# A change to a kernel

A Trainium2 kernel in raw Bass. Each change is traced through the code before it is run; then its result is given, and at the end why.

## The inputs

From the reference program:

~~~python
kernel_name = 'mk_perceiver_d4_seqx_r4_e7b688'
~~~

The reference program's inputs, by name, type and shape:

~~~text
x: float32 [32, 32, 256]
ctx_1024: float32 [32, 257, 256]
mask_BxS2_ff1: float32 [32, 257]
L0_xattn_wq: float32 [256, 256]
L0_xattn_wk: float32 [256, 256]
L0_xattn_wv: float32 [256, 256]
L0_xattn_ln_gamma: float32 [256]
L0_xattn_ln_beta: float32 [256]
L0_xattn_dense_w: float32 [256, 256]
L0_xattn_dense_b: float32 [256]
L0_attn_W_Q: float32 [256, 256]
L0_attn_W_K: float32 [256, 256]
L0_attn_W_V: float32 [256, 256]
L0_attn_W_O: float32 [256, 256]
L0_ffn_scale: float32 [256]
L0_ffn_centroids: float32 [8, 256]
L0_ffn_up_w: float32 [8, 256, 1024]
L0_ffn_down_w: float32 [8, 512, 256]
L1_xattn_ln_g: float32 [256]
L1_xattn_ln_b: float32 [256]
L1_xattn_cln_g: float32 [256]
L1_xattn_cln_b: float32 [256]
L1_xattn_Wq: float32 [256, 1024]
L1_xattn_Wkv: float32 [256, 128]
L1_xattn_Wo: float32 [1024, 256]
L1_xattn_Wff1: float32 [256, 2048]
L1_xattn_Wff2: float32 [1024, 256]
L1_attn_W_attn: float32 [1536, 256]
L1_attn_W_proj: float32 [256, 1024]
L1_ffn_gate_w: float32 [8, 256]
L1_ffn_gate_b: float32 [8]
L1_ffn_w1: float32 [8, 256, 1024]
L1_ffn_b1: float32 [8, 1024]
L1_ffn_w3: float32 [8, 256, 1024]
L1_ffn_b3: float32 [8, 1024]
L1_ffn_w2: float32 [8, 512, 256]
L1_ffn_b2: float32 [8, 256]
L1_ffn_sw1: float32 [256, 1024]
L1_ffn_sb1: float32 [1024]
L1_ffn_sw3: float32 [256, 1024]
L1_ffn_sb3: float32 [1024]
L1_ffn_sw2: float32 [512, 256]
L1_ffn_sb2: float32 [256]
L2_xattn_Wq: float32 [256, 256]
L2_xattn_bq: float32 [256]
L2_xattn_Wk: float32 [256, 256]
L2_xattn_bk: float32 [256]
L2_xattn_Wv: float32 [256, 256]
L2_xattn_bv: float32 [256]
L2_xattn_Wo: float32 [256, 256]
L2_xattn_bo: float32 [256]
L2_attn_w_q: float32 [256, 256]
L2_attn_w_k: float32 [256, 64]
L2_attn_w_v: float32 [256, 64]
L2_attn_w_o: float32 [256, 256]
L2_ffn_gate_w: float32 [8, 256]
L2_ffn_expert_w: float32 [8, 256, 256]
L3_xattn_Wq: float32 [256, 512]
L3_xattn_Wkv: float32 [256, 1024]
L3_xattn_Wout: float32 [512, 256]
L3_xattn_gm: float32 [256]
L3_xattn_bm: float32 [256]
L3_xattn_gl: float32 [256]
L3_xattn_bl: float32 [256]
L3_attn_Wq: float32 [256, 256]
L3_attn_Wk: float32 [256, 256]
L3_attn_Wv: float32 [256, 256]
L3_attn_gq: float32 [16]
L3_attn_gk: float32 [16]
L3_attn_Wo: float32 [256, 256]
L3_attn_bo: float32 [256]
L3_attn_ln_w: float32 [256]
L3_attn_ln_b: float32 [256]
L3_ffn_Wg: float32 [256, 6]
L3_ffn_bg: float32 [6]
L3_ffn_W1: float32 [6, 256, 512]
L3_ffn_b1: float32 [6, 512]
L3_ffn_W2: float32 [6, 512, 256]
L3_ffn_b2: float32 [6, 256]
~~~

## The kernel

This version passes the check below. Parts that the changes do not touch are left out, as marked.

~~~python
from contextlib import ExitStack
import concourse.bass as bass
import numpy as np
from concourse import mybir
F32 = mybir.dt.float32
ALU = mybir.AluOpType
ACT = mybir.ActivationFunctionType
AX = mybir.AxisListType
P = 128
B, S, D = 32, 32, 256
CTX = 257
NT = B * S // P
C = D // P
# ... lines 14 to 22 left out
        self.H = self.sb("H", [P, NT, D])
        self.HT = self.sb("HT", [P, C, NT * P])
        self.weights = [self.sb("weights0", [P, 6400]), self.sb("weights1", [P, 10880])]
        self.ident = self.sb("ident", [P, P])
# ... lines 27 to 35 left out
        self.PS = es.enter_context(nc.psum_tensor("PS", [P, 8, 512], F32))
        self.consts_in = self.sem("consts_in")
# ... lines 38 to 46 left out
    def sb(self, name, shape, es=None):
        return (es or self.es).enter_context(self.nc.sbuf_tensor(name, shape, F32))
    def sem(self, name):
        self.sems.append(self.nc.alloc_semaphore(name=name))
        return self.sems[-1]
# ... lines 52 to 84 left out
        self.sem, self.n, self.i = core.sem(name), 0, None
# ... lines 86 to 100 left out
        self.core = core
# ... lines 102 to 125 left out
        self.core = core
# ... lines 127 to 135 left out
        for half in range(2):
# ... lines 137 to 142 left out
    def scalar(self, act, dst, scale=None, bias=None):
        c, nc, n = self.core, self.core.nc, self.uses["act"]
        self.uses["act"] += 1
        for half in range(2):
# ... lines 147 to 155 left out
    def vector(self, dve, dst, scale=None, bias=None):
        c, nc, n = self.core, self.core.nc, self.uses["dve"]
        self.uses["dve"] += 1
        for half in range(2):
# ... lines 160 to 171 left out
def bcast(ap, axis, n):
    shape = list(ap.shape)
    shape.insert(axis, n)
    return ap.unsqueeze(axis).to_broadcast(shape)
class SelfAttention:
    def __init__(self, core, es, name, kind, scale):
        self.core, self.name, self.kind, self.scale = core, name, kind, scale
        sb = lambda n, shape: core.sb(f"{name}_{n}", shape, es)
        sem = lambda n: core.sem(f"{name}_{n}")
        self.Q, self.K, self.V = (sb(n, [P, NT, D]) for n in "QKV")
        self.QT, self.KT = (sb(n, [P, C, NT * P]) for n in ("QT", "KT"))
        self.spread = [sb(f"spread{i}", [P, C, TB, 8, S]) for i in range(2)]
        self.scores = [sb(f"scores{i}", [P, 16, S]) for i in range(2)]
        self.probs = [sb(f"probs{i}", [P, 16, S]) for i in range(2)]
        self.probsT = [sb(f"probsT{i}", [P, 16, S]) for i in range(2)]
        self.top = [sb(f"top{i}", [P, 16]) for i in range(2)]
        self.factor = sb("factor", [P, NT, 16])
        self.qk_done, self.v_done = sem("qk_done"), sem("v_done")
        self.qk_copied, self.v_copied = sem("qk_copied"), sem("v_copied")
# ... lines 191 to 197 left out
        nc, PS = self.core.nc, self.core.PS
# ... lines 199 to 210 left out
        nc, PS = self.core.nc, self.core.PS
# ... lines 212 to 216 left out
        nc, PS = self.core.nc, self.core.PS
# ... lines 218 to 234 left out
        nc, PS = self.core.nc, self.core.PS
# ... lines 236 to 258 left out
        nc, PS = self.core.nc, self.core.PS
# ... lines 260 to 279 left out
        nc, PS, step = self.core.nc, self.core.PS, self.core.dve_step
# ... lines 281 to 316 left out
        nc, PS = self.core.nc, self.core.PS
# ... lines 318 to 325 left out
    def output_vector(self, dve, bias=None):
        nc, PS, X = self.core.nc, self.core.PS, self.core.X
# ... lines 328 to 344 left out
def at_least(eng, sem, value):
    if not isinstance(value, int) or value > 0:
        eng.wait_ge(sem, value)
class Experts:
    def __init__(self, core, es, name, layer, kind, n, width):
        self.core, self.name, self.kind, self.n, self.layer, self.width = core, name, kind, n, layer, width
        sb = lambda x, shape: core.sb(f"{name}_{x}", shape, es)
        sem = lambda x: core.sem(f"{name}_{x}")
        self.pairs = 2 if kind == "swiglu" else 1
        self.per_half = 4 * self.pairs
        self.hidden = [sb(f"hidden{i}", [P, 4, 512]) for i in range(2)]
        self.side = [sb(f"side{i}", [P, 512]) for i in range(2)]
# ... lines 357 to 361 left out
        self.up_done, self.side_done = sem("up_done"), sem("side_done")
        self.hidden_done, self.down_done, self.summed = sem("hidden_done"), sem("down_done"), sem("summed")
# ... lines 364 to 424 left out
        nc, PS, w = self.core.nc, self.core.PS, self.slots[slot]
# ... lines 426 to 443 left out
        nc, PS = self.core.nc, self.core.PS
# ... lines 445 to 455 left out
    def step_scalar(self, e, slot):
        nc, PS, act, w = self.core.nc, self.core.PS, self.act, self.slots[slot]
        for u in range(2 * self.per_half):
# ... lines 459 to 464 left out
            elif self.kind == "gelu":
                if u % self.per_half == 0:
                    at_least(act, self.down_done, e * 8 + (4 * half - 4))
                nc.scalar.activation(self.hidden[half][:, m, :], PS[:, bank, :], ACT.Gelu,
                                     bias=w["b1"][:, m:m + 1]).then_inc(self.hidden_done, 1)
            else:
# ... lines 471 to 474 left out
                if pair == 0:
# ... lines 476 to 478 left out
                    nc.scalar.activation(self.sigmoid[u // 2 % 2][:], self.gated[u // 2 % 2][:], ACT.Sigmoid,
                                         scale=1.702).then_inc(self.sigmoid_done, 1)
# ... lines 481 to 491 left out
    def units(self, e, slot, half):
        nc, PS, dve, w, step = self.core.nc, self.core.PS, self.dve, self.slots[slot], self.core.dve_step
# ... lines 494 to 519 left out
        nc, PS, dve = self.core.nc, self.core.PS, self.dve
# ... lines 521 to 537 left out
    nc, PS, n = core.nc, core.PS, wg.shape[2]
# ... lines 539 to 544 left out
        self.core, self.n = core, n
        self.gateT = core.sb(f"{name}_gateT", [n, NT * P], es)
        self.flipped, self.copied, self.done, self.added = (core.sem(f"{name}_bias_{x}") for x in ("flipped", "copied", "done", "added"))
    def tensor(self, pe, gate, gate_done, b2):
        nc, PS = self.core.nc, self.core.PS
# ... lines 550 to 560 left out
        nc, PS, X = self.core.nc, self.core.PS, self.core.X
# ... lines 562 to 566 left out
def exists(b):
    return not isinstance(b, int) or b < B
# ... lines 569 to 583 left out
        self.core = core
# ... lines 585 to 652 left out
def l0_cross(core, load_next):
    nc, PS, norm, flip, dve_step = core.nc, core.PS, core.norm, core.flip, core.dve_step
# ... lines 655 to 665 left out
    with ExitStack() as es:
        sb = lambda name, shape: core.sb("l0x_" + name, shape, es)
        ctxT = [sb(f"ctxT{i}", [P, C, CTX]) for i in range(2)]
# ... lines 669 to 820 left out
        def _(dve):
# ... lines 822 to 845 left out
            def keys_values(k_rows, v_rows, psum, scale, em_cols):
                n = psum.shape[1]
                for h in range(n):
                    nc.vector.tensor_scalar(scale[:, 2 * h + 1:2 * h + 2], scale[:, 2 * h + 1:2 * h + 2],
                                            em_cols[:, h, 1:2], None, ALU.mult)
                    last = nc.vector.scalar_tensor_tensor(k_rows[:, h, :], psum[:, h, 0, :], scale[:, 2 * h:2 * h + 1],
                                                          gamma[0:psum.shape[0], :], ALU.mult, ALU.mult)
                dve_step(dve, last)
                for h in range(n):
                    nc.vector.scalar_tensor_tensor(v_rows[:, h, :, 0:P], psum[:, h, 1, :].rearrange("p (c d) -> p c d", c=C),
                                                   scale[:, 2 * h + 1:2 * h + 2],
                                                   gamma[0:psum.shape[0], :].rearrange("p (c d) -> p c d", c=C), ALU.mult, ALU.mult)
                    nc.vector.tensor_copy(v_rows[:, h, :, P:RW], bcast(em_cols[:, h, :], 1, C))
                dve_step(dve, nc.vector.tensor_tensor(k_rows, k_rows, bcast(beta[0:psum.shape[0], :], 1, n), ALU.add))
                return nc.vector.tensor_scalar(k_rows, k_rows, 0.0, 1e-6, ALU.max, ALU.add)
# ... lines 861 to 869 left out
            def prepare(b, j):
                dve.wait_ge(std_done, b + 2)
                dve_step(dve, nc.vector.reciprocal(rstd[j][:], std[j][:]))
                nc.vector.tensor_scalar(vr_one[j][:], vr_left[:], core.ident[0:B, bass.ds(b, 1)], None, ALU.mult)
                keys_values(kp[j][:], vr[j][:], PS[:, 2 * j:2 * j + 2, :].rearrange("p t (k d) -> p t k d", k=2), rstd[j][:],
                            em[:, b, :, :]).then_inc(kv_ready, 1)
# ... lines 876 to 913 left out
def l0_self(core, load_next):
# ... lines 915 to 918 left out
    with ExitStack() as es:
# ... lines 920 to 927 left out
        def _(pe):
            pe.wait_ge(core.consts_in, 16)
# ... lines 930 to 969 left out
def l0_feed_forward(core, load_next):
    nc, PS, norm, flip, dve_step = core.nc, core.PS, core.norm, core.flip, core.dve_step
    E = EXPERTS[2][0]
    w = core.arena(2)
    cent, scale, number = w.take(C, E), w.take(C), w.take(E)
    with ExitStack() as es:
        ex = Experts(core, es, "l0f", 2, "glu", *EXPERTS[2])
        sb = lambda n, shape: core.sb("l0f_" + n, shape, es)
# ... lines 978 to 991 left out
        def _(pe):
            pe.wait_ge(core.consts_in, 16)
# ... lines 994 to 996 left out
            for t in range(NT):
                for c in range(C):
                    tok = slice(t * P, (t + 1) * P)
# ... lines 1000 to 1006 left out
        def _(act):
# ... lines 1008 to 1013 left out
            nc.scalar.activation(size[:], size[:], ACT.Sqrt, bias=core.eps6, scale=1.0 / D).then_inc(rooted, 1)
            act.wait_ge(core.weights_in[2], 16)
            flip.scalar(act, XT, scale)
            ex.scalar(act)
        @block.vector
        def _(dve):
# ... lines 1020 to 1030 left out
            flip.vector(dve, XT, scale)
# ... lines 1032 to 1041 left out
def l1_cross(core, load_next):
    nc, PS, norm, flip, dve_step, cn = core.nc, core.PS, core.norm, core.flip, core.dve_step, core.ctx_norm
    HB = 8
    DH = 64
    w = core.arena(3)
    wq, wkv, wo = w.take(C, HB * P), w.take(C, 3 * DH), w.take(HB, D)
    ff1, ff2 = w.take(C, 2 * HB * P), w.take(HB, D)
    ln_g, ln_b, cln_g, cln_b = w.take(C), w.take(C), w.take(C), w.take(C)
    scale = DH ** -0.5
    U = 4
    with ExitStack() as es:
        sb = lambda n, shape: core.sb("l1x_" + n, shape, es)
        two = lambda n, shape: [sb(f"{n}{i}", shape) for i in range(2)]
# ... lines 1055 to 1070 stand in the diff
        pv_done, out_copied, out_done = sem("pv_done"), sem("out_copied"), sem("out_done")
        block = es.enter_context(nc.Block())
        @block.sync
# ... lines 1074 to 1079 stand in the diff
                    sp.dma_start(ctx[j][:], core.dram["ctx"][2 * i + (j + 2), 0:2 * P, :].rearrange("(h p) d -> p h d", p=P)).then_inc(cn.slot_in[j], 16)
# ... lines 1081 to 1094 stand in the diff
            pe.wait_ge(core.weights_in[3], 16)
            flip.tensor(pe, core.H, normed_done, 0)
            flip.ready(pe, "pe")
            for n in range(2 * HB):
                o, half = n // 2, n % 2
# ... lines 1100 to 1105 left out
            for n in range(2 * HB):
                m, half = n // 2, n % 2
                if n >= 2:
                    pe.wait_ge(hidden_done, n - 1)
                for g in range(2):
                    for c in range(C):
                        done = nc.tensor.matmul(PS[:, 2 * (n % 2) + g, :], ff1[:, c, (g * HB + m) * P:(g * HB + m + 1) * P],
                                                core.HT[:, c, half * 512:(half + 1) * 512], start=(c == 0), stop=(c == 1))
                done.then_inc(up_done, 1)
            pe.wait_ge(hidden_done, 2 * HB)
            pe.wait_ge(q_copied, 2 * HB)
            for t in range(NT):
                if t >= 3:
                    pe.wait_ge(ff_added, t - 2)
                for m in range(HB):
                    done = nc.tensor.matmul(PS[:, 4 + t % 3, 0:D], hidden[:, m, t * P:(t + 1) * P], ff2[:, m, :], start=(m == 0), stop=(m == HB - 1))
# ... lines 1122 to 1198 stand in the diff
                                            wo[:, m, :], start=(m == 0), stop=(m == HB - 1))
                if t % 2:
                    done.then_inc(out_done, 1)
        @block.scalar
        def _(act):
# ... lines 1204 to 1208 left out
            for n in range(2 * HB):
                o, half = n // 2, n % 2
                act.wait_ge(q_done, n + 1)
                nc.scalar.copy(QT[:, o, half * 512:(half + 1) * 512], PS[:, 4 + n % 4, :]).then_inc(q_copied, 1)
            for n in range(2 * HB):
# ... lines 1214 to 1228 stand in the diff
                    done = nc.scalar.activation(probs[j][:, u, :], PS[:, u, 0:CTX], ACT.Exp, bias=top[j][:, u:u + 1], scale=scale,
                                                accum_out=total[j][:, u:u + 1])
# ... lines 1231 to 1253 stand in the diff
            over_batches(act, first, turn, last)
        @block.vector
        def _(dve):
            dve.wait_ge(core.x_in, 16)
            norm.vector(dve, core.X, core.H, rows_done)
            dve.wait_ge(rows_done, NT)
            norm.vector(dve, core.H, core.H, normed_done)
            dve.wait_ge(core.weights_in[3], 16)
            flip.vector(dve, core.HT, ln_g, ln_b)
            if not cn.computed:
                cn.vector_stats(dve, ctx)
# ... lines 1265 to 1271 stand in the diff
            if not cn.computed:
                cn.vector_finish(dve)
            for c in range(C):
                done = nc.vector.tensor_scalar(last_cols[:, c, :], cn.lastT[:, c, :], cln_g[:, c:c + 1], cln_b[:, c:c + 1], ALU.mult, ALU.add)
# ... lines 1276 to 1294 stand in the diff
                nc.vector.tensor_scalar(top[j][:], top[j][:], -scale, None, ALU.mult).then_inc(top_done, 1)
            def weights(b, j):
                dve.wait_ge(exps_done, b + 1)
                dve_step(dve, nc.vector.reciprocal(total[j][:], total[j][:]))
                for u in range(U):
                    done = nc.vector.tensor_scalar(probs[j][:, u, :], probs[j][:, u, :], total[j][:, u:u + 1], None, ALU.mult)
# ... lines 1301 to 1326 stand in the diff
            for n in range(NT // 2):
                dve.wait_ge(out_done, n + 1)
                x = core.X[:, 2 * n:2 * n + 2, :]
                nc.vector.tensor_tensor(x, PS[:, 4 + n, :].rearrange("p (t d) -> p t d", t=2), x, ALU.add)
        cn.loads, cn.computed = cn.loads + B // 2 * (1 if cn.computed else 2), True
def l1_self(core, load_next):
    nc, PS, norm, flip, dve_step = core.nc, core.PS, core.norm, core.flip, core.dve_step
    SETS, HEADS, DH = 4, 16, D // 16
    QB = SETS * C
# ... lines 1336 to 1339 left out
    scale = DH ** -0.5
    with ExitStack() as es:
        sb = lambda n, shape: core.sb("l1a_" + n, shape, es)
        two = lambda n, shape: [sb(f"{n}{i}", shape) for i in range(2)]
        sem = lambda n: core.sem("l1a_" + n)
        QT, KT = sb("QT", [P, QB, NT * P]), sb("KT", [P, C, NT * P])
        V = sb("V", [P, NT, HEADS // 2, 2, 2, DH])
        spread = two("spread", [P, C, TB, 8, S])
        scores, probsT = two("scores", [P, HEADS, S]), two("probsT", [P, HEADS, SETS, S])
        probs = [sb(f"probs{i}", [P, HEADS, S]) for i in range(3)]
        top, total = two("top", [P, HEADS]), two("total", [P, HEADS])
        rowsT = sb("rowsT", [P, C, SETS, TB, S])
        rows_done, zeros_set, qk_done, v_done = sem("rows_done"), sem("zeros_set"), sem("qk_done"), sem("v_done")
        qk_act, qk_dve, v_copied = sem("qk_act"), sem("qk_dve"), sem("v_copied")
# ... lines 1354 to 1361 left out
        def _(pool):
            nc.gpsimd.memset(V[:], 0.0).then_inc(zeros_set, 1)
# ... lines 1364 to 1375 left out
            for n in range(UNITS):
                pool.wait_ge(total_done, n + 1)
                p = probs[n % 3][:]
# ... lines 1379 to 1382 left out
        def _(pe):
            pe.wait_ge(core.consts_in, 16)
# ... lines 1385 to 1387 left out
            for n in range(C + QB):
                weight, at = (wk, n * P) if n < C else (wq, (n - C) * P)
# ... lines 1390 to 1396 left out
            for t in range(NT):
# ... lines 1398 to 1400 left out
                if t % 2:
                    done.then_inc(v_done, 1)
            pe.wait_ge(v_copied, NT // 2)
# ... lines 1404 to 1447 left out
        def _(act):
# ... lines 1449 to 1451 left out
            for n in range(C + QB):
                act.wait_ge(qk_done, 2 * n + 1)
                dst = KT[:, n, :] if n < C else QT[:, n - C, :]
                nc.scalar.copy(dst[:, 0:512], PS[:, 4 + 2 * (n % 2), :]).then_inc(qk_act, 1)
            for n in range(UNITS + SETS):
                t, g = n // SETS, n % SETS
                if n < UNITS:
# ... lines 1459 to 1461 left out
                    nc.scalar.activation(probs[n % 3][:], scores[n % 2][:], ACT.Exp, scale=scale).then_inc(exps_done, 1)
# ... lines 1463 to 1469 left out
        def _(dve):
# ... lines 1471 to 1478 left out
            for j in range(NT // 2):
                dve.wait_ge(v_done, j + 1)
# ... lines 1481 to 1483 left out
                done.then_inc(v_copied, 1)
# ... lines 1485 to 1488 left out
            for n in range(UNITS + SETS + 2):
# ... lines 1490 to 1507 left out
                if 2 <= n <= UNITS + 1:
# ... lines 1509 to 1512 left out
                    nc.vector.transpose(probsT[m // SETS % 2][:, :, m % SETS, :], probs[m % 3][:]).then_inc(probsT_done, 1)
# ... lines 1514 to 1521 left out
def l1_feed_forward(core, load_next):
    nc, PS, norm, flip, dve_step = core.nc, core.PS, core.norm, core.flip, core.dve_step
    E = EXPERTS[5][0] - 1
    w = core.arena(5)
    wg, bg, b2, number = w.take(C, E), w.take(E), w.take(D), w.take(E)
    with ExitStack() as es:
        ex = Experts(core, es, "l1f", 5, "swiglu", *EXPERTS[5])
        bias = OutputBias(core, es, "l1f", E + 1)
        sb = lambda n, shape: core.sb("l1f_" + n, shape, es)
# ... lines 1531 to 1541 left out
        def _(pe):
            pe.wait_ge(core.consts_in, 16)
# ... lines 1544 to 1547 left out
            bias.tensor(pe, gate, weighed, b2)
# ... lines 1549 to 1558 left out
        def _(dve):
# ... lines 1560 to 1579 left out
            bias.vector(dve)
            ex.vector(dve, core.X, gate)
def l2_cross(core, load_next):
    nc, PS, norm, flip, dve_step = core.nc, core.PS, core.norm, core.flip, core.dve_step
# ... lines 1584 to 1589 left out
    scale = 16.0 ** -0.5
    U = 4
    with ExitStack() as es:
        sb = lambda n, shape: core.sb("l2x_" + n, shape, es)
        two = lambda n, shape: [sb(f"{n}{i}", shape) for i in range(2)]
        sem = lambda n: core.sem("l2x_" + n)
        QT, AT = sb("QT", [P, C, NT * P]), sb("AT", [P, C, NT * P])
        ctxT, spread, kT = two("ctxT", [P, C, CTX]), two("spread", [P, C, 8, S]), two("kT", [P, C, CTX])
        V, V_last = two("V", [P, 2, D]), two("V_last", [U, U, 64])
        last_rows, V_last_all = sb("last_rows", [B, D]), sb("V_last_all", [U, B, U, 64])
        probs, probsT, probsT_last = two("probs", [P, U, CTX]), two("probsT", [P, 2, U * P]), two("probsT_last", [U, P])
        top, total, own_out = two("top", [P, U]), two("total", [P, U]), sb("own_out", [P, C, 4, S])
        rows_done, q_done, q_copied = sem("rows_done"), sem("q_done"), sem("q_copied")
        ctx_in = [sem("ctx_in0"), sem("ctx_in1")]
        spread_done, k_done, v_done, k_copied, v_copied = (sem(n) for n in ("spread_done", "k_done", "v_done", "k_copied", "v_copied"))
# ... lines 1605 to 1611 stand in the diff
        @block.sync
        def _(sp):
            for j in range(2):
                sp.dma_start(ctxT[j][:], core.dram["ctxT"][j]).then_inc(ctx_in[j], 16)
            load_next(sp)
            sp.wait_ge(last_rows_done, 1)
            sp.dma_start(last_v_dram, last_rows[:]).then_inc(last_stored, 16)
            sp.wait_ge(last_stored, 16)
            sp.wait_ge(zeros_set, 1)
            for u in range(U):
                sp.dma_start(V_last_all[u:u + 1, :, u, :], last_v_dram[:, u * 64:(u + 1) * 64].unsqueeze(0)).then_inc(last_placed, 16)
            with sp.Fori(0, B // 2 - 1) as i:
                for j in range(2):
                    sp.wait_ge(k_done, 2 * i + (j + 1))
                    sp.dma_start(ctxT[j][:], core.dram["ctxT"][2 * i + (j + 2)]).then_inc(ctx_in[j], 16)
        @block.gpsimd
        def _(pool):
            nc.gpsimd.memset(V_last_all[:], 0.0).then_inc(zeros_set, 1)
            pool.wait_ge(core.weights_in[6], 16)
            pool.wait_ge(q_copied, 4)
            def prepare(b, j):
                at_least(pool, sim_done, b - 1)
                for c in range(C):
                    last = nc.gpsimd.tensor_tensor(spread[j][:, c], bcast(QT[:, c, bass.ds(b * S, S)], 1, 8), bcast(head_of, 2, S), ALU.mult)
                last.then_inc(spread_done, 1)
                at_least(pool, pv_done, b - 1)
                nc.gpsimd.tensor_copy(V_last[j][:].unsqueeze(1), V_last_all[:, bass.ds(b, 1), :, :]).then_inc(V_last_done, 1)
            pool.wait_ge(last_placed, 16 * U)
            prepare(0, 0)
            prepare(1, 1)
            with pool.Fori(0, B // 2 - 1) as i:
                for j in range(2):
                    prepare(2 * i + (j + 2), j)
        @block.tensor
        def _(pe):
            pe.wait_ge(core.consts_in, 16)
# ... lines 1648 to 1658 left out
            last.then_inc(last_v_done, 1)
            def keys_values(b, j):
                pe.wait_ge(ctx_in[j], 8 * b + (16 - 8 * j))
                for half in range(2):
                    for c in range(C):
                        last = nc.tensor.matmul(PS[:, 5, half * D:(half + 1) * D], ctxT[j][:, c, half * P:(half + 1) * P], wv[:, c, :], start=(c == 0), stop=(c == 1))
                last.then_inc(v_done, 1)
                for o in range(C):
                    for c in range(C):
                        last = nc.tensor.matmul(PS[:, 4 + 2 * o, 0:CTX], wk[:, c, o * P:(o + 1) * P], ctxT[j][:, c, :], start=(c == 0), stop=(c == 1))
                last.then_inc(k_done, 1)
            def sim(b, j):
                pe.wait_ge(spread_done, b + 1)
                for u in range(U):
                    c = u // 2
                    last = nc.tensor.matmul(PS[:, u, 0:CTX], spread[j][:, c, 4 * (u % 2):4 * (u % 2) + 4, :].rearrange("p h q -> p (h q)"),
                                            kT[j][:, c, :], start=True, stop=True)
                last.then_inc(sim_done, 1)
            def flip_probs(b, j):
# ... lines 1678 to 1681 left out
                nc.tensor.transpose(PS[0:U, 6, 3 * P:4 * P], probs[j][:, :, 2 * P], core.ident[:]).then_inc(pt_done, 1)
            def weigh(b, j):
                pe.wait_ge(pt_copied_act, b + 1)
                pe.wait_ge(pt_copied_dve, b + 1)
                pe.wait_ge(V_last_done, b + 1)
                pe.wait_ge(own_done, b + 1)
                for c in range(C):
                    for par in range(2):
                        u = 2 * c + par
                        out = PS[64 * par:64 * (par + 1), 7, c * P:(c + 1) * P]
                        for half in range(2):
                            nc.tensor.matmul(out, V[j][:, half, u * 64:(u + 1) * 64], probsT[j][:, half, u * P:(u + 1) * P], start=(half == 0), stop=False)
                        last = nc.tensor.matmul(out, V_last[j][:, u, :], probsT_last[j][:], start=False, stop=True)
                last.then_inc(pv_done, 1)
            def first():
                pe.wait_ge(q_copied, 4)
                for b in range(2):
                    if b:
                        pe.wait_ge(v_copied, b)
                        pe.wait_ge(k_copied, b)
                    keys_values(b, b)
                pe.wait_ge(k_copied, 1)
                sim(0, 0)
            def turn(b, j):
                pe.wait_ge(v_copied, b + 2)
                pe.wait_ge(k_copied, b + 2)
# ... lines 1708 to 1724 left out
        def _(act):
# ... lines 1726 to 1729 left out
            for n in range(4):
                o, half = n // 2, n % 2
                act.wait_ge(q_done, n + 1)
                nc.scalar.activation(QT[:, o, half * 512:(half + 1) * 512], PS[:, n, :], ACT.Identity, bias=bq[:, o:o + 1]).then_inc(q_copied, 1)
            def copy_keys(b, j):
                act.wait_ge(k_done, b + 1)
                for o in range(C):
                    done = nc.scalar.activation(kT[j][:, o, :], PS[:, 4 + 2 * o, 0:CTX], ACT.Identity, bias=bk[:, o:o + 1])
                done.then_inc(k_copied, 1)
            def exps(b, j):
                act.wait_ge(top_done, b + 1)
                for u in range(U):
                    done = nc.scalar.activation(probs[j][:, u, :], PS[:, u, 0:CTX], ACT.Exp, bias=top[j][:, u:u + 1], scale=scale,
                                                accum_out=total[j][:, u:u + 1])
                done.then_inc(exps_done, 1)
            def copy_probs(b, j):
                act.wait_ge(pt_done, b + 1)
                nc.scalar.copy(probsT[j][:, 0, :], PS[:, 4, :]).then_inc(pt_copied_act, 1)
# ... lines 1748 to 1758 left out
        def _(dve):
# ... lines 1760 to 1763 left out
            dve.wait_ge(last_v_done, 1)
            nc.vector.tensor_tensor(last_rows[:], PS[0:B, 7, 0:D], bv[0:B, :], ALU.add).then_inc(last_rows_done, 1)
            dve.sem_inc(own_done, 1)
            def copy_values(b, j):
                dve.wait_ge(v_done, b + 1)
                at_least(dve, pv_done, b - 1)
                nc.vector.tensor_tensor(V[j][:], PS[:, 5, :].rearrange("p (k d) -> p k d", k=2), bcast(bv, 1, 2), ALU.add).then_inc(v_copied, 1)
            def tops(b, j):
                dve.wait_ge(sim_done, b + 1)
                dve_step(dve, nc.vector.reduce_max(top[j][:], PS[:, 0:U, 0:CTX], AX.X))
                nc.vector.tensor_scalar(top[j][:], top[j][:], -scale, None, ALU.mult).then_inc(top_done, 1)
# ... lines 1775 to 1780 left out
            def copy_probs(b, j):
                dve.wait_ge(pt_done, b + 1)
# ... lines 1783 to 1884 left out
def l2_feed_forward(core, load_next):
    nc, PS, norm, flip, dve_step = core.nc, core.PS, core.norm, core.flip, core.dve_step
    E = 8
# ... lines 1888 to 1890 left out
        sb = lambda n, shape: core.sb("l2f_" + n, shape, es)
# ... lines 1892 to 1944 left out
def l3_cross(core, load_next):
    nc, PS, norm, flip, cn = core.nc, core.PS, core.norm, core.flip, core.ctx_norm
    dve_step, pool_step = core.dve_step, core.pool_step
    HEADS, DH = 8, 64
    M = HEADS // 2
    KEYS, REST = CTX + S, CTX + S - 2 * P
# ... lines 1951 to 1954 left out
    scale = DH ** 0.5
    with ExitStack() as es:
        sb = lambda n, shape: core.sb("l3x_" + n, shape, es)
        two = lambda n, shape: [sb(f"{n}{i}", shape) for i in range(2)]
        sem = lambda n: core.sem("l3x_" + n)
        QT = OT = sb("QT", [P, M, NT * P])
        QW = sb("QW", [P, C, HEADS, NT * P])
        last_cols, last_rows = sb("last_cols", [P, C, B]), sb("last_rows", [B, D])
        ctx, hat, tokens = two("ctx", [P, 2, D]), two("hat", [P, 2, D]), two("tokens", [P, 2, D])
        keysT, queries = two("keysT", [P, C, KEYS]), two("queries", [P, C, HEADS * S])
        probs, probsT = two("probs", [P, 2, KEYS]), two("probsT", [P, 2, HEADS * S])
# ... lines 1966 to 1974 left out
        last_done, hat_done, ctx_flipped, ctxT_copied = sem("last_done"), sem("hat_done"), sem("ctx_flipped"), sem("ctxT_copied")
        prep_done, tokens_done, sim_done, top_done = sem("prep_done"), sem("tokens_done"), sem("sim_done"), sem("top_done")
        exps_done, probs_done, pt_done, pt_act, pt_dve = (sem(n) for n in ("exps_done", "probs_done", "pt_done", "pt_act", "pt_dve"))
        pv_done, px_copied, out_done, out_act, out_dve, proj_done = (sem(n) for n in ("pv_done", "px_copied", "out_done", "out_act", "out_dve", "proj_done"))
        tile = lambda b: core.dram["ctx"][b, 0:2 * P, :].rearrange("(h p) d -> p h d", p=P)
        before = 16 * (cn.loads + (0 if cn.computed else B // 2))
# ... lines 1981 to 2016 left out
        def _(pool):
# ... lines 2018 to 2021 left out
            def prepare(b, j):
                at_least(pool, sim_done, b - 1)
                nc.gpsimd.tensor_copy(queries[j][:].rearrange("p c (h q) -> p c h q", q=S), QW[:, :, :, bass.ds(b * S, S)])
                nc.gpsimd.tensor_copy(keysT[j][:, :, 2 * P:2 * P + S], core.HT[:, :, bass.ds(b * S, S)])
                nc.gpsimd.tensor_copy(keysT[j][:, :, KEYS - 1:KEYS], last_cols[:, :, bass.ds(b, 1)]).then_inc(prep_done, 1)
# ... lines 2027 to 2043 left out
        def _(pe):
# ... lines 2045 to 2069 left out
            def flip_context(b, j):
                pe.wait_ge(hat_done, b + 1)
                at_least(pe, ctxT_copied, b)
                for c in range(C):
                    for half in range(2):
                        done = nc.tensor.transpose(PS[:, 6, (2 * c + half) * P:(2 * c + half + 1) * P], hat[j][:, half, c * P:(c + 1) * P], core.ident[:])
                done.then_inc(ctx_flipped, 1)
            def sim(b, j):
                pe.wait_ge(ctxT_copied, b + 1)
                pe.wait_ge(prep_done, b + 1)
                for u in range(2):
                    for c in range(C):
                        done = nc.tensor.matmul(PS[:, 2 * j + u, 0:KEYS], queries[j][:, c, u * P:(u + 1) * P], keysT[j][:, c, :],
                                                start=(c == 0), stop=(c == 1))
                done.then_inc(sim_done, 1)
# ... lines 2085 to 2091 left out
            def weigh(b, j):
                pe.wait_ge(pt_act, b + 1)
                pe.wait_ge(pt_dve, b + 1)
                pe.wait_ge(tokens_done, b + 1)
                pe.wait_ge(rest_in[j], 16 * b + (32 - 16 * j))
                pe.wait_ge(px_copied, b + 1)
                for c in range(C):
                    out = PS[:, 7, c * 2 * P:(c + 1) * 2 * P]
                    for half in range(2):
                        nc.tensor.matmul(out, tokens[j][:, half, c * P:(c + 1) * P], probsT[j][:, half, :], start=(half == 0), stop=False)
                    done = nc.tensor.matmul(out, rest[j][:, c * P:(c + 1) * P], probsT_rest[j], start=False, stop=True)
                done.then_inc(pv_done, 1)
# ... lines 2104 to 2139 left out
        def _(act):
# ... lines 2141 to 2162 left out
            def copy_context(b, j):
                act.wait_ge(ctx_flipped, b + 1)
                at_least(act, sim_done, b - 1)
                for c in range(C):
                    done = nc.scalar.activation(keysT[j][:, c, 0:2 * P], PS[:, 6, c * 2 * P:(c + 1) * 2 * P], ACT.Identity,
                                                bias=bm[:, c:c + 1], scale=gm[:, c:c + 1])
                done.then_inc(ctxT_copied, 1)
            def exps(b, j):
                act.wait_ge(top_done, b + 1)
                for u in range(2):
                    done = nc.scalar.activation(probs[j][:, u, :], PS[:, 2 * j + u, 0:KEYS], ACT.Exp, bias=top[j][:, u:u + 1], scale=scale,
                                                accum_out=total[j][:, u:u + 1])
                done.then_inc(exps_done, 1)
# ... lines 2176 to 2223 left out
            def tops(b, j):
                dve.wait_ge(sim_done, b + 1)
                dve_step(dve, nc.vector.reduce_max(top[j][:], PS[:, 2 * j:2 * j + 2, 0:KEYS], AX.X))
                nc.vector.tensor_scalar(top[j][:], top[j][:], -scale, None, ALU.mult).then_inc(top_done, 1)
# ... lines 2228 to 2348 left out
def l3_feed_forward(core, load_next):
    nc, PS, norm, flip, dve_step = core.nc, core.PS, core.norm, core.flip, core.dve_step
    E = EXPERTS[11][0]
# ... lines 2352 to 2355 left out
        bias = OutputBias(core, es, "l3f", E)
        sb = lambda n, shape: core.sb("l3f_" + n, shape, es)
# ... lines 2358 to 2428 left out
        core = Core(nc, es, dram)
# ... lines 2430 to 2478 left out
    wkv = a["L1_xattn_Wkv"]
# ... lines 2480 to 2532 left out
~~~

## The check

Each version is built for the chip and then run in the instruction-level simulator with its race detector on. The run must end, and the outputs must be finite and agree with the reference within bounds. A version can fail by a data race, a semaphore race, a deadlock, NaN or inf, wrong values, a read of memory that it has not written, or a refusal by the build. The simulator fills memory that was never written with NaN and refuses most reads of bytes that still belong to an earlier tile.

## Change 1, to the kernel above

~~~diff
--- before.py
+++ after.py
@@ -1055,16 +1055,20 @@
         sem = lambda n: core.sem("l1x_" + n)
         QT = sb("QT", [P, HB, NT * P])
         hidden = AT = sb("AT", [P, HB, NT * P])
-        side = two("side", [P, 512])
+        side = [core.H[:, 2 * i:2 * i + 2, :].rearrange("p t d -> p (t d)") for i in range(2)]
         last_cols = sb("last_cols", [P, C, B])
         ctx, ctx_n, ctxT = two("ctx", [P, 2, D]), two("ctx_n", [P, 2, D]), two("ctxT", [P, C, CTX])
-        queries, kT, V, V_last = two("queries", [P, HB, S]), two("kT", [P, CTX]), two("V", [P, 2, DH]), two("V_last", [1, DH])
-        probs, probsT, probsT_last = two("probs", [P, U, CTX]), two("probsT", [P, 2, U * P]), two("probsT_last", [1, U * P])
+        queries, kT, V, V_last = two("queries", [P, HB, S]), two("kT", [P, CTX]), two("V", [P, 2, DH]), two("V_last", [U, U, DH])
+        last_rows, V_last_all = sb("last_rows", [B, DH]), sb("V_last_all", [U, B, DH])
+        probs, probsT, probsT_last = two("probs", [P, U, CTX]), two("probsT", [P, 2, U * P]), two("probsT_last", [U, P])
         top, total = two("top", [P, U]), two("total", [P, U])
         cn.allocate(es, "l1x")
         rows_done, normed_done, q_done, q_copied = sem("rows_done"), sem("normed_done"), sem("q_done"), sem("q_copied")
         up_done, side_done, hidden_done, ff_done, ff_added = (sem(n) for n in ("up_done", "side_done", "hidden_done", "ff_done", "ff_added"))
-        last_cols_done, ctx_normed, ctx_flipped, ctxT_act, ctxT_dve = (sem(n) for n in ("last_cols_done", "ctx_normed", "ctx_flipped", "ctxT_act", "ctxT_dve"))
+        last_cols_done, ctx_normed, ctx_flipped, ctxT_copied = (sem(n) for n in ("last_cols_done", "ctx_normed", "ctx_flipped", "ctxT_copied"))
+        last_v_done, last_rows_done, last_stored = sem("last_v_done"), sem("last_rows_done"), sem("last_stored")
+        last_placed = sem("last_placed")
+        last_v_dram = nc.dram_tensor("l1x_last_v_dram", (B, DH), F32).ap()
         queries_done, k_done, v_done, k_copied, v_copied = (sem(n) for n in ("queries_done", "k_done", "v_done", "k_copied", "v_copied"))
         sim_done, top_done, exps_done, probs_done = (sem(n) for n in ("sim_done", "top_done", "exps_done", "probs_done"))
         pt_done, pt_copied_act, pt_copied_dve = sem("pt_done"), sem("pt_copied_act"), sem("pt_copied_dve")
@@ -1074,6 +1078,11 @@
         def _(sp):
             cn.load(sp, ctx)
             load_next(sp)
+            sp.wait_ge(last_rows_done, 1)
+            sp.dma_start(last_v_dram, last_rows[:]).then_inc(last_stored, 16)
+            sp.wait_ge(last_stored, 16)
+            for u in range(U):
+                sp.dma_start(V_last_all[u:u + 1, :, :], last_v_dram.unsqueeze(0)).then_inc(last_placed, 16)
             with sp.Fori(0, B // 2 - 1) as i:
                 for j in range(2):
                     sp.wait_ge(ctx_normed, 2 * i + (j + 1))
@@ -1081,14 +1090,20 @@
         @block.gpsimd
         def _(pool):
             pool.wait_ge(q_copied, 2 * HB)
-            def copy_queries(b, j):
+            pool.wait_ge(last_cols_done, 1)
+            pool.wait_ge(last_placed, 16 * U)
+            pool.wait_ge(core.consts_in, 16)
+            def prepare(b, j):
                 at_least(pool, sim_done, b - 1)
-                nc.gpsimd.tensor_copy(queries[j][:], QT[:, :, bass.ds(b * S, S)]).then_inc(queries_done, 1)
-            copy_queries(0, 0)
-            copy_queries(1, 1)
+                at_least(pool, pv_done, b - 1)
+                nc.gpsimd.tensor_copy(queries[j][:], QT[:, :, bass.ds(b * S, S)])
+                nc.gpsimd.tensor_tensor(V_last[j][:], V_last_all[:, bass.ds(b, 1), :].to_broadcast([U, U, DH]), bcast(core.ident[0:U, 0:U], 2, DH), ALU.mult)
+                nc.gpsimd.tensor_copy(ctxT[j][:, :, 2 * P:CTX], last_cols[:, :, bass.ds(b, 1)]).then_inc(queries_done, 1)
+            prepare(0, 0)
+            prepare(1, 1)
             with pool.Fori(0, B // 2 - 1) as i:
                 for j in range(2):
-                    copy_queries(2 * i + (j + 2), j)
+                    prepare(2 * i + (j + 2), j)
         @block.tensor
         def _(pe):
             pe.wait_ge(core.consts_in, 16)
@@ -1122,77 +1137,80 @@
                 done.then_inc(ff_done, 1)
             if not cn.computed:
                 cn.tensor(pe)
+            pe.wait_ge(ff_added, NT)
+            pe.wait_ge(last_cols_done, 1)
+            for c in range(C):
+                done = nc.tensor.matmul(PS[0:B, 6, 0:DH], last_cols[:, c, :], wkv[:, c, P:P + DH], start=(c == 0), stop=(c == 1))
+            done.then_inc(last_v_done, 1)
             def flip_context(b, j):
                 pe.wait_ge(ctx_normed, b + 1)
-                at_least(pe, ctxT_act, b)
-                at_least(pe, ctxT_dve, b)
                 for c in range(C):
                     for half in range(2):
-                        done = nc.tensor.transpose(PS[:, 4 + c, half * P:(half + 1) * P], ctx_n[j][:, half, c * P:(c + 1) * P], core.ident[:])
+                        done = nc.tensor.transpose(PS[:, 5, (2 * c + half) * P:(2 * c + half + 1) * P], ctx_n[j][:, half, c * P:(c + 1) * P], core.ident[:])
                 done.then_inc(ctx_flipped, 1)
             def keys_values(b, j):
-                pe.wait_ge(ctxT_act, b + 1)
-                pe.wait_ge(ctxT_dve, b + 1)
-                at_least(pe, k_copied, b)
-                at_least(pe, v_copied, b)
+                pe.wait_ge(ctxT_copied, b + 1)
+                pe.wait_ge(queries_done, b + 1)
+                for half in range(2):
+                    for c in range(C):
+                        done = nc.tensor.matmul(PS[:, 6, half * DH:(half + 1) * DH], ctxT[j][:, c, half * P:(half + 1) * P], wkv[:, c, P:P + DH], start=(c == 0), stop=(c == 1))
+                done.then_inc(v_done, 1)
                 for c in range(C):
-                    done = nc.tensor.matmul(PS[:, 6, 0:CTX], wkv[:, c, 0:P], ctxT[j][:, c, :], start=(c == 0), stop=(c == 1))
+                    done = nc.tensor.matmul(PS[:, 4, 0:CTX], wkv[:, c, 0:P], ctxT[j][:, c, :], start=(c == 0), stop=(c == 1))
                 done.then_inc(k_done, 1)
-                for half in range(3):
-                    out = PS[:, 7, half * DH:(half + 1) * DH] if half < 2 else PS[0:1, 7, 2 * DH:3 * DH]
-                    for c in range(C):
-                        done = nc.tensor.matmul(out, ctxT[j][:, c, half * P:min((half + 1) * P, CTX)], wkv[:, c, P:P + DH], start=(c == 0), stop=(c == 1))
-                done.then_inc(v_done, 1)
-            def sim(b, j, units):
-                for u in units:
+            def sim(b, j):
+                pe.wait_ge(queries_done, b + 1)
+                for u in (0, 2, 1, 3):
                     rows = slice(DH * (u // 2), DH * (u // 2) + DH)
                     done = nc.tensor.matmul(PS[:, u, 0:CTX], queries[j][rows, 4 * (u % 2):4 * (u % 2) + 4, :].rearrange("p h q -> p (h q)"),
                                             kT[j][rows, :], start=True, stop=True)
-                return done
+                done.then_inc(sim_done, 1)
             def flip_probs(b, j):
                 pe.wait_ge(probs_done, b + 1)
-                for half in range(2):
+                for half in (1, 0):
                     for u in range(U):
-                        nc.tensor.transpose(PS[:, half, u * P:(u + 1) * P], probs[j][:, u, half * P:(half + 1) * P], core.ident[:])
-                for u in range(U):
-                    done = nc.tensor.transpose(PS[0:1, 2, u * P:(u + 1) * P], probs[j][:, u, 2 * P:CTX], core.ident[:])
-                done.then_inc(pt_done, 1)
+                        nc.tensor.transpose(PS[:, 4 + half, u * P:(u + 1) * P], probs[j][:, u, half * P:(half + 1) * P], core.ident[:])
+                nc.tensor.transpose(PS[0:U, 6, 3 * P:4 * P], probs[j][:, :, 2 * P], core.ident[:]).then_inc(pt_done, 1)
             def weigh(b, j):
                 pe.wait_ge(pt_copied_act, b + 1)
                 pe.wait_ge(pt_copied_dve, b + 1)
-                pe.wait_ge(v_copied, b + 1)
-                for par in range(2):
-                    out = PS[DH * par:DH * (par + 1), 3, 0:2 * P]
-                    cols = slice(par * 2 * P, (par + 1) * 2 * P)
-                    for half in range(2):
-                        nc.tensor.matmul(out, V[j][:, half, :], probsT[j][:, half, cols], start=(half == 0), stop=False)
-                    done = nc.tensor.matmul(out, V_last[j][:], probsT_last[j][:, cols], start=False, stop=True)
+                pe.wait_ge(out_copied, b + 1)
+                for half in range(2):
+                    for par in range(2):
+                        nc.tensor.matmul(PS[DH * par:DH * (par + 1), 7, 0:2 * P], V[j][:, half, :], probsT[j][:, half, par * 2 * P:(par + 1) * 2 * P],
+                                         start=(half == 0), stop=False)
+                for n in range(2):
+                    for par in range(2):
+                        done = nc.tensor.matmul(PS[DH * par:DH * (par + 1), 7, n * P:(n + 1) * P], V_last[j][:, 2 * par + n, :], probsT_last[j][:],
+                                                start=False, stop=True)
                 done.then_inc(pv_done, 1)
             def first():
-                pe.wait_ge(ff_added, NT)
-                pe.wait_ge(last_cols_done, 1)
                 flip_context(0, 0)
+                pe.wait_ge(ctxT_copied, 1)
+                flip_context(1, 1)
+                pe.wait_ge(last_rows_done, 1)
                 keys_values(0, 0)
-                flip_context(1, 1)
+                flip_context(2, 0)
+                pe.wait_ge(v_copied, 1)
                 pe.wait_ge(k_copied, 1)
-                pe.wait_ge(queries_done, 1)
-                sim(0, 0, range(U)).then_inc(sim_done, 1)
+                keys_values(1, 1)
+                sim(0, 0)
             def turn(b, j):
-                keys_values(b + 1, 1 - j)
+                pe.wait_ge(v_copied, b + 2)
+                pe.wait_ge(k_copied, b + 2)
+                pe.wait_ge(ctxT_copied, b + 3 if exists(b + 2) else B)
                 flip_probs(b, j)
+                sim(b + 1, 1 - j)
+                weigh(b, j)
+                if exists(b + 3):
+                    flip_context(b + 3, 1 - j)
                 if exists(b + 2):
-                    flip_context(b + 2, j)
-                weigh(b, j)
-                pe.wait_ge(k_copied, b + 2)
-                pe.wait_ge(queries_done, b + 2)
-                sim(b + 1, 1 - j, range(3))
-                pe.wait_ge(out_copied, b + 1)
-                sim(b + 1, 1 - j, [3]).then_inc(sim_done, 1)
+                    keys_values(b + 2, j)
             def last(b, j):
                 flip_probs(b, j)
                 weigh(b, j)
             over_batches(pe, first, turn, last)
-            pe.wait_ge(out_copied, B)
+            pe.wait_ge(out_copied, B + 1)
             for t in range(NT):
                 for m in range(HB):
                     done = nc.tensor.matmul(PS[:, 4 + t // 2, (t % 2) * D:(t % 2 + 1) * D], AT[:, m, t * P:(t + 1) * P],
@@ -1214,15 +1232,18 @@
                 act.wait_ge(up_done, n + 1)
                 if n >= 2:
                     act.wait_ge(hidden_done, n - 1)
-                nc.scalar.activation(side[n % 2][:], PS[:, 2 * (n % 2) + 1, :], ACT.Silu).then_inc(side_done, 1)
+                nc.scalar.activation(side[n % 2], PS[:, 2 * (n % 2) + 1, :], ACT.Silu).then_inc(side_done, 1)
             if not cn.computed:
                 cn.scalar(act)
             def copy_context(b, j):
                 act.wait_ge(ctx_flipped, b + 1)
-                nc.scalar.activation(ctxT[j][:, 0, 0:2 * P], PS[:, 4, 0:2 * P], ACT.Identity, bias=cln_b[:, 0:1], scale=cln_g[:, 0:1]).then_inc(ctxT_act, 1)
+                at_least(act, k_done, b - 1)
+                for c in range(C):
+                    done = nc.scalar.activation(ctxT[j][:, c, 0:2 * P], PS[:, 5, c * 2 * P:(c + 1) * 2 * P], ACT.Identity, bias=cln_b[:, c:c + 1], scale=cln_g[:, c:c + 1])
+                done.then_inc(ctxT_copied, 1)
             def copy_keys(b, j):
                 act.wait_ge(k_done, b + 1)
-                nc.scalar.copy(kT[j][:], PS[:, 6, 0:CTX]).then_inc(k_copied, 1)
+                nc.scalar.copy(kT[j][:], PS[:, 4, 0:CTX]).then_inc(k_copied, 1)
             def exps(b, j):
                 act.wait_ge(top_done, b + 1)
                 for u in range(U):
@@ -1231,23 +1252,27 @@
                 done.then_inc(exps_done, 1)
             def copy_probs(b, j):
                 act.wait_ge(pt_done, b + 1)
-                nc.scalar.copy(probsT[j][:, 0, :], PS[:, 0, :]).then_inc(pt_copied_act, 1)
+                nc.scalar.copy(probsT[j][:, 0, :], PS[:, 4, :]).then_inc(pt_copied_act, 1)
             def copy_out(b, j):
                 act.wait_ge(pv_done, b + 1)
-                nc.scalar.copy(AT[:, :, bass.ds(b * S, S)], PS[:, 3, 0:2 * P].rearrange("p (m q) -> p m q", m=HB)).then_inc(out_copied, 1)
+                nc.scalar.copy(AT[:, :, bass.ds(b * S, S)], PS[:, 7, 0:2 * P].rearrange("p (m q) -> p m q", m=HB)).then_inc(out_copied, 1)
             def first():
                 act.wait_ge(ff_done, NT)
+                act.sem_inc(out_copied, 1)
                 copy_context(0, 0)
+                copy_context(1, 1)
                 copy_keys(0, 0)
-                copy_context(1, 1)
+                copy_context(2, 0)
+                copy_keys(1, 1)
                 exps(0, 0)
             def turn(b, j):
-                copy_keys(b + 1, 1 - j)
                 copy_probs(b, j)
+                exps(b + 1, 1 - j)
+                copy_out(b, j)
+                if exists(b + 3):
+                    copy_context(b + 3, 1 - j)
                 if exists(b + 2):
-                    copy_context(b + 2, j)
-                copy_out(b, j)
-                exps(b + 1, 1 - j)
+                    copy_keys(b + 2, j)
             def last(b, j):
                 copy_probs(b, j)
                 copy_out(b, j)
@@ -1265,7 +1290,7 @@
             for n in range(2 * HB):
                 m, half = n // 2, n % 2
                 dve.wait_ge(side_done, n + 1)
-                nc.vector.tensor_tensor(hidden[:, m, half * 512:(half + 1) * 512], PS[:, 2 * (n % 2), :], side[n % 2][:], ALU.mult).then_inc(hidden_done, 1)
+                nc.vector.tensor_tensor(hidden[:, m, half * 512:(half + 1) * 512], PS[:, 2 * (n % 2), :], side[n % 2], ALU.mult).then_inc(hidden_done, 1)
             for t in range(NT):
                 dve.wait_ge(ff_done, t + 1)
                 nc.vector.tensor_tensor(core.X[:, t, :], PS[:, 4 + t % 3, 0:D], core.X[:, t, :], ALU.add).then_inc(ff_added, 1)
@@ -1276,19 +1301,18 @@
             done.then_inc(last_cols_done, 1)
             dve.wait_ge(last_cols_done, 1)
             before = 16 * (cn.loads + (0 if cn.computed else B // 2))
+            dve.wait_ge(last_v_done, 1)
+            nc.vector.tensor_copy(last_rows[:], PS[0:B, 6, 0:DH]).then_inc(last_rows_done, 1)
             def norm_context(b, j):
+                at_least(dve, ctx_flipped, b - 1)
                 dve.wait_ge(cn.slot_in[j], 8 * b + (before + 16 - 8 * j))
                 for h in range(2):
                     done = nc.vector.tensor_scalar(ctx_n[j][:, h, :], ctx[j][:, h, :], cn.rstd[:, b, h:h + 1], cn.shift[:, b, h:h + 1], ALU.mult, ALU.add)
                 done.then_inc(ctx_normed, 1)
-            def copy_context(b, j):
-                dve.wait_ge(ctx_flipped, b + 1)
-                nc.vector.tensor_copy(ctxT[j][:, :, 2 * P:CTX], last_cols[:, :, bass.ds(b, 1)])
-                nc.vector.tensor_scalar(ctxT[j][:, 1, 0:2 * P], PS[:, 5, 0:2 * P], cln_g[:, 1:2], cln_b[:, 1:2], ALU.mult, ALU.add).then_inc(ctxT_dve, 1)
             def copy_values(b, j):
                 dve.wait_ge(v_done, b + 1)
-                nc.vector.tensor_copy(V[j][:].rearrange("p h d -> p (h d)"), PS[:, 7, 0:2 * DH])
-                nc.vector.tensor_copy(V_last[j][:], PS[0:1, 7, 2 * DH:3 * DH]).then_inc(v_copied, 1)
+                at_least(dve, pv_done, b - 1)
+                nc.vector.tensor_copy(V[j][:].rearrange("p h d -> p (h d)"), PS[:, 6, 0:2 * DH]).then_inc(v_copied, 1)
             def tops(b, j):
                 dve.wait_ge(sim_done, b + 1)
                 dve_step(dve, nc.vector.reduce_max(top[j][:], PS[:, 0:U, 0:CTX], AX.X))
@@ -1301,26 +1325,24 @@
                 done.then_inc(probs_done, 1)
             def copy_probs(b, j):
                 dve.wait_ge(pt_done, b + 1)
-                nc.vector.tensor_copy(probsT[j][:, 1, :], PS[:, 1, :])
-                nc.vector.tensor_copy(probsT_last[j][:], PS[0:1, 2, :]).then_inc(pt_copied_dve, 1)
+                nc.vector.tensor_copy(probsT[j][:, 1, :], PS[:, 5, :])
+                nc.vector.tensor_copy(probsT_last[j][:], PS[0:U, 6, 3 * P:4 * P]).then_inc(pt_copied_dve, 1)
             def first():
                 norm_context(0, 0)
                 norm_context(1, 1)
-                copy_context(0, 0)
+                norm_context(2, 0)
                 copy_values(0, 0)
-                copy_context(1, 1)
+                copy_values(1, 1)
                 tops(0, 0)
-                norm_context(2, 0)
                 weights(0, 0)
             def turn(b, j):
-                copy_values(b + 1, 1 - j)
                 copy_probs(b, j)
-                if exists(b + 2):
-                    copy_context(b + 2, j)
-                tops(b + 1, 1 - j)
                 if exists(b + 3):
                     norm_context(b + 3, 1 - j)
+                tops(b + 1, 1 - j)
                 weights(b + 1, 1 - j)
+                if exists(b + 2):
+                    copy_values(b + 2, j)
             def last(b, j):
                 copy_probs(b, j)
             over_batches(dve, first, turn, last, lambda i: dve_step.enter(i, 4), dve_step.leave)
@@ -1605,7 +1627,7 @@
         sim_done, top_done, exps_done, probs_done = sem("sim_done"), sem("top_done"), sem("exps_done"), sem("probs_done")
         last_v_done, last_rows_done, last_placed, V_last_done = sem("last_v_done"), sem("last_rows_done"), sem("last_placed"), sem("V_last_done")
         zeros_set, last_stored = sem("zeros_set"), sem("last_stored")
-        last_v_dram = nc.dram_tensor("last_v_dram", (B, D), F32).ap()
+        last_v_dram = nc.dram_tensor("l2x_last_v_dram", (B, D), F32).ap()
         pt_done, pt_copied_act, pt_copied_dve = sem("pt_done"), sem("pt_copied_act"), sem("pt_copied_dve")
         pv_done, own_done, at_done, out_done = (sem(n) for n in ("pv_done", "own_done", "at_done", "out_done"))
         block = es.enter_context(nc.Block())
~~~

### Trace

1. The hunks in order, all in `l1_cross` except the last.
- Allocations: `side` becomes two views of `core.H`. `V_last` becomes [4, 4, 64] and `probsT_last` [4, 128]. `last_rows`, `V_last_all`, `last_v_dram` and four semaphores are new. `ctxT_act` and `ctxT_dve` merge into `ctxT_copied`.
- sync: stores `last_rows`, then places it on four partitions.
- gpsimd: `prepare` writes `queries`, `V_last` and the last column of `ctxT`.
- tensor: last-row V product in bank 6; context flips all in bank 5; v in bank 6, k in bank 4; probability flips in 4, 5 and 6; output in bank 7. `first` and `turn` are reordered, and the waits inside `flip_context` go.
- scalar: copies both context chunks, reads banks 4, 5 and 7, and adds `act.sem_inc(out_copied, 1)`.
- vector: `last_rows` copy, new waits, new order.
- `l2_cross`: only a DRAM name changes.

2. Is `core.H` free when ScalarE writes `side[0]` = H[:, 0:2, :]? `flip.tensor(pe, core.H, ...)` reads H, and the up matmuls come later on TensorE. The Trainium skill's TensorE page says that matmuls start and complete in program order, so `act.wait_ge(up_done, n + 1)` covers those reads. The view is 2·256 = 512 columns. Slot reuse is held by `hidden_done >= n - 1`. This use closes.

3. Shapes of the last-key path. `V_last_all[:, bass.ds(b, 1), :]` is [4, 1, 64], broadcast to [4, 4, 64]. The identity operand is [4, 4] broadcast over 64. The result holds v on the diagonal (p = u) and 0 elsewhere. In `weigh`, par=1, n=0 uses column block 2, giving v times row 2 of `probsT_last`, placed at partitions 64:128, columns 0:128. The main product for par=1 takes columns 256:512 of `probsT`, whose first 128 are unit 2. They agree. The operands are SBUF only, legal for GpSimd. All four `V_last_all` partitions are written, and the pool waits for `16 * U` = 64, the full sum of the four DMAs.

4. Accumulation bits in bank 7: par 0 writes quadrants 0 and 1, par 1 quadrants 2 and 3. Each start covers only its own quadrants, and the later `start=False` matmuls find their bits set. That is sound.

5. Startup dependency cycle? VectorE waits `last_v_done` 1, which TensorE gives after `ff_added` 8 and `last_cols_done`. VectorE then gives `last_rows_done`; sync stores and places; pool runs prepare(0) and prepare(1), whose `at_least` values are -1 and 0 and drop out. TensorE needs `ctx_normed` 1 for flip 0, `ctxT_copied` 1, `last_rows_done` 1 and `queries_done` 1 for keys 0. VectorE's norm 2 needs `ctx_flipped >= 1` and the slot-0 reload, which sync issues after `ctx_normed >= 1`. No cycle appears.

6. Middle trip, turn(4, 0). TensorE waits `v_copied` 6, `k_copied` 6 and `ctxT_copied` 7, so bank 6 (values 5), bank 4 (keys 5) and bank 5 (context 6) have been read out. flip_probs(4) writes banks 5, 4 and 6. `probs_done` 5 follows the exps of 4, so sim(5) may write banks 0 to 3. `weigh` waits for both probability copies and `out_copied` 5. That count is 1 from `sem_inc` plus outputs 0 to 3, so bank 7 is free. flip_context(7) then writes bank 5, whose context reader finished at `ctxT_copied` 7 and whose probability reader finished at `pt_copied_dve` 5. keys_values(6) writes 6 and 4, also released. The turn is ordered.

7. Buffer reuse in that trip: copy_context(7) waits `k_done` 6, so keys 5 have stopped reading `ctxT[1]`. prepare(6) waits `sim_done` 5 and `pv_done` 5. copy_values(6) waits `pv_done` 5. norm_context(7) waits `ctx_flipped` 6. Each covers the previous user of its slot.

8. Does `first` give bank 5 the same protection? The removed lines were `at_least(pe, ctxT_act, b)` and `at_least(pe, ctxT_dve, b)` in `flip_context`. Now TensorE runs:
- flip_context(0, 0) into bank 5;
- `pe.wait_ge(ctxT_copied, 1)`, context 0 copied;
- flip_context(1, 1) into bank 5, `ctx_flipped` = 2;
- `last_rows_done` 1;
- keys_values(0, 0), waiting `ctxT_copied` 1 and `queries_done` 1;
- flip_context(2, 0) into bank 5, all 512 columns, waiting only `ctx_normed` 3.
ScalarE meanwhile runs copy_context(1, 1), which reads bank 5 after `ctx_flipped >= 2` and raises `ctxT_copied` to 2. No wait on the TensorE queue before flip 2 asks for 2.

9. Could that order come indirectly? `ctx_normed` 3 is from norm_context(2, 0), which waits `ctx_flipped >= 1` and `slot_in[0]`. The load behind that slot waits `ctx_normed >= 1`. `queries_done` 1 comes from prepare(0), which waits `q_copied`, `last_cols_done`, `last_placed` and `consts_in`. `last_rows_done` precedes the `norm_context` calls on VectorE. None follows ScalarE's second context copy. `k_copied` 1 would imply it, since copy_keys(0, 0) sits after copy_context(1, 1) on the strict FIFO ScalarE queue, but `pe.wait_ge(k_copied, 1)` stands after flip 2. Keys 0 take time between the flips, yet issue time is no ordering.

10. So TensorE's transposes for context 2 and ScalarE's read of context 1 touch the same bytes of PS bank 5 with nothing between them. The skill's PSUM page makes a TensorE write against a ScalarE access in one bank and quadrant a collision, with no hardware arbitration. An overtaken read would also put context 2 into `ctxT[1]`.

11. The rest of `first`: keys_values(1, 1) waits `v_copied` 1, `k_copied` 1, and in itself `ctxT_copied` 2 and `queries_done` 2, so banks 6 and 4 are free. sim(0, 0) needs keys 0 in `kT[0]`, closed by `k_copied` 1. `last_rows` in bank 6 is read before keys 0 through `last_rows_done`.

12. Last trip: with b = 30, exists(32) is false, so the wait is `ctxT_copied` 32, which is reached. `out_copied` ends at 33 = B + 1. SBUF growth per partition is about 8 KiB (`V_last_all`) + 1.5 + 0.25 - 3 - 4, near 2.75 KiB; the total cannot be formed. `over_batches` and the internals of `cn` are left out.

13. Weighing: data paths, counts and steady turns hold. The one fault is the missing order in `first` between copy_context(1, 1) on ScalarE and flip_context(2, 0) on TensorE in bank 5. It lies on the path of every run, and a detector working from semaphore order should report it whatever the timing. The forecast is a data race, with wrong values only a secondary possibility.

Verdict before the run: it fails with a data race (chance of passing: 6 in 100).

### Result

The version failed with a data race.

~~~text
PsumBankConflict: PSUM bank conflict (core 0): PE WRITE(PS) and the earlier Activation READ(PS) both use PSUM bank 5, partitions 0-31, and nothing orders them: the earlier instruction is Activation instruction #331 and engine PE is only synchronized with Activation instructions through #329.
Prior Instruction I-4026 : ACT Activation out=[dt.float32@l1x_ctxT1_set+257:[[514, 128], [1, 256]]] in=[dt.float32@PS_set+2816:[[4096, 128], [1, 256]], dt.float32@weights1_set+10631:[[10880, 128], [1, 1]], dt.float32@weights1_set+10629:[[10880, 128], [1, 1]], 0] func=ActivationFunctionType.Identity  update:S[l1x_ctxT_copied]++1
Current Instruction I-3610 :  PE Matmult wait:S[l1x_ctx_normed]>=3 out=[dt.float32@PS_set+2560:[[4096, 128], [1, 128]]] in=[dt.float32@ident_set:[[128, 128], [1, 128]], dt.float32@l1x_ctx_n0_set:[[512, 128], [1, 128]]] start_tensor_calc=True stop_tensor_calc=True is_transpose=True tile_size=(128, 128) tile_position=(0, 0) 
~~~

## Trying a fix

Step 8 found this fault. Activation #331 is the second chunk of `copy_context(1, 1)`: PS+2816 into `l1x_ctxT1`+257. The Matmult waiting `l1x_ctx_normed>=3` is `flip_context(2, 0)`, writing PS+2560. #329 matches `ctxT_copied` 1, so PE needs 2 before that flip.

~~~diff
--- before.py
+++ after.py
@@ -1191,4 +1191,5 @@
                 pe.wait_ge(last_rows_done, 1)
                 keys_values(0, 0)
+                pe.wait_ge(ctxT_copied, 2)
                 flip_context(2, 0)
                 pe.wait_ge(v_copied, 1)
~~~

`ctxT_copied` 2 is raised by the last read of bank 5 for context 1, so flip 2 now follows it. ScalarE reaches that copy after `ctx_flipped` 2, which flip 1 already gave, and its `k_done` wait drops out there; no cycle forms. Count 3 needs flip 2, after the wait. Turns already wait for the matching copy. The remaining risk is a second fault hidden by the first, in left-out code or the SBUF total, and it looks small. Chance of passing: 90 in 100.

The patched version stopped with an error in the simulator.

~~~text
RuntimeError: I-3670: start=False matmul into PS outside an open accumulation group in that PSUM bank (none started, already stopped, or the data belongs to another group): missing start=True?
~~~

### A second try, on top of the first

The bank 5 conflict no longer shows; another fault that it hid now does. The message names I-3670, a `start=False` matmul outside an open group in its bank. In `weigh`, each parity opens one group over bank 7, columns `0:2 * P`. The last-key matmul for n=0 carries `stop=True`, closing that parity's group. For n=1 the next one, columns `P:2 * P`, is `start=False, stop=True` and finds it stopped. That I-3670 is this matmul is likely; its operands are not printed. The change's split of the last-key product set this off. Step 4 examined only the bits. Here each parity's start needs exactly one matching stop. Stopping only at n=1 would leave narrow matmuls inside a wide group; one group per unit follows the passing `l2_cross` form.

~~~diff
--- before.py
+++ after.py
@@ -1176,12 +1176,11 @@
                 pe.wait_ge(pt_copied_dve, b + 1)
                 pe.wait_ge(out_copied, b + 1)
-                for half in range(2):
-                    for par in range(2):
-                        nc.tensor.matmul(PS[DH * par:DH * (par + 1), 7, 0:2 * P], V[j][:, half, :], probsT[j][:, half, par * 2 * P:(par + 1) * 2 * P],
-                                         start=(half == 0), stop=False)
                 for n in range(2):
                     for par in range(2):
-                        done = nc.tensor.matmul(PS[DH * par:DH * (par + 1), 7, n * P:(n + 1) * P], V_last[j][:, 2 * par + n, :], probsT_last[j][:],
-                                                start=False, stop=True)
+                        u = 2 * par + n
+                        out = PS[DH * par:DH * (par + 1), 7, n * P:(n + 1) * P]
+                        for half in range(2):
+                            nc.tensor.matmul(out, V[j][:, half, :], probsT[j][:, half, u * P:(u + 1) * P], start=(half == 0), stop=False)
+                        done = nc.tensor.matmul(out, V_last[j][:, u, :], probsT_last[j][:], start=False, stop=True)
                 done.then_inc(pv_done, 1)
             def first():
~~~

Every unit now opens, accumulates and stops its own group over identical columns before another opens in its quadrants. The start for n=1 clears bits but keeps the finished data of n=0. Columns `u * P` hold the same probabilities as before, so values stand. `pv_done` stays on the last matmul and no wait changes. A third fault hidden behind the stop, in later trips or in left-out code, is the remaining risk and weighs modestly. Chance of passing: 88 in 100.

The patched version passed the check.

The first run no longer shows the bank 5 conflict, and the last run passes both hunks together; the patched version was not run on a chip. The wait cures the race. The regrouping only meets the simulator's group rule, and gives up the wide products and the half-first order: twelve matmuls per turn instead of eight. That I-3670 is the n=1 matmul stays likely. The second try says outright that the split of the last-key product set this off. `stop=(n == 1)` in the last-key matmuls was another place, not tried.

## Why change 1 failed

The deciding rule is from the Trainium skill's PSUM page: two engines may not use one bank and quadrant unordered. Before the change, `at_least(pe, ctxT_act, b)` and `at_least(pe, ctxT_dve, b)` protected the context banks. `turn` has a replacement wait; `first` had none for flip 2.

The second fault is under the simulator's rule, from its message: here the `start=False` matmul I-3670 needs a group still open in its bank. The bits alone do not meet that rule. On the same PSUM page, `last_mm` has no observable effect on hardware and the bits stay set, so the early stop by itself would not change the sums there.

The code leaves a chip without the order in bank 5 too: if the accesses overlap, the PSUM page gives `PSUM_COLLISION` and mostly wrong read data. Keys 0 stand between the flips and may hide it on a given run (not run).

The trace in hindsight. Step 8 decided the race by listing TensorE's waits in `first`; step 9 rightly excluded `ctx_normed`, `queries_done` and `last_rows_done`.

One false phrase, in step 1: "the waits inside `flip_context` go". Two of three go; `pe.wait_ge(ctx_normed, b + 1)` stays. Step 8 has it right.

Step 4 weighed the written-bits and not the stops, so "That is sound" holds for the bits and not for the check. Step 13's "The one fault" is wrong, and its "steady turns hold" is true of the waits only: with the race mended, the next run stopped on an accumulation group.

Step 10's "same bytes" holds for the whole flip; the reported pair has disjoint columns.

The patched version keeps the waits and the order of calls in the steady turns, so it supports steps 6 and 7 in the simulator. Steps 12 and 13 leaned on left-out `over_batches` and `cn` code.

To carry over. When a change puts successive batches into one PSUM bank and moves the write-after-read waits out of a helper into its callers, check every call in the prologue as well as the steady turn: each new write must be ordered after each other engine's latest read in the same bank and quadrant, for instance by a wait for the count that this reader raises or through a chain of other waits. When it splits the last product of an accumulation group, check the stops as well as the written-bits: as the message puts it, the simulator here refused a `start=False` matmul outside an open accumulation group in that PSUM bank.
